# A change to a kernel

A Trainium2 kernel in Tile. Each change is traced through the code before it is run; then its result is given, and at the end why.

## The inputs

The reference program's inputs, by name, type and shape:

~~~text
x: float32 [64, 256, 256]
adj: float32 [256, 256]
L0_gnn_W1: float32 [512, 256]
L0_gnn_b1: float32 [256]
L0_gnn_W2: float32 [256, 1]
L0_gnn_b2: float32 [1]
L0_gnn_Wa: float32 [256, 256]
L0_gnn_ba: float32 [256]
L0_gnn_Wm: float32 [256, 256]
L0_gnn_bm: float32 [256]
L0_gnn_beta1: float32 []
L0_gnn_beta2: float32 []
L0_gnn_beta3: float32 []
L1_gnn_W1: float32 [512, 256]
L1_gnn_b1: float32 [256]
L1_gnn_W2: float32 [256, 1]
L1_gnn_b2: float32 [1]
L1_gnn_Wa: float32 [256, 256]
L1_gnn_ba: float32 [256]
L1_gnn_Wm: float32 [256, 256]
L1_gnn_bm: float32 [256]
L1_gnn_beta1: float32 []
L1_gnn_beta2: float32 []
L1_gnn_beta3: float32 []
L2_gnn_W1: float32 [256, 256]
L2_gnn_W2: float32 [256]
L2_gnn_b2: float32 [1]
L2_gnn_bias2: float32 [256]
L3_gnn_W1: float32 [512, 256]
L3_gnn_b1: float32 [256]
L3_gnn_W2: float32 [256, 1]
L3_gnn_b2: float32 [1]
L3_gnn_Wa: float32 [256, 256]
L3_gnn_ba: float32 [256]
L3_gnn_Wm: float32 [256, 256]
L3_gnn_bm: float32 [256]
L3_gnn_beta1: float32 []
L3_gnn_beta2: float32 []
L3_gnn_beta3: float32 []
~~~

## The kernel

This version passes the check below.

~~~python
from contextlib import ExitStack
import concourse.bass as bass
import concourse.tile as tile
from concourse import mybir
from concourse.masks import make_identity
from concourse._compat import with_exitstack
FP = mybir.dt.float32
I32 = mybir.dt.int32
AF = mybir.ActivationFunctionType
ALU = mybir.AluOpType
AX = mybir.AxisListType
P = 128
B, N, D = 64, 256, 256
GNN = ("L0_gnn_", "L1_gnn_", "L3_gnn_")
LAST = GNN[2]
LEFT = 64
REST, DIAGONAL, BLOCKS = 0, 1, 5
EARLY = slice(0, BLOCKS + 16)
LATE = slice(BLOCKS + 16, BLOCKS + 32)
REST_OF_IT = 99
FAST = [(k, 0, i) for k in range(2) for i in range(4)] + [(0, 1, 0), (0, 1, 1)]
FETCHED = [(1, 1, i) for i in range(4)] + [(0, 1, 2), (0, 1, 3)]
ORDER = (
    [(k, 0, i) for i in range(4) for k in range(2)],
    [(0, 1, 0), (1, 1, 0), (1, 1, 1), (0, 1, 1), (1, 1, 2), (1, 1, 3), (0, 1, 2), (0, 1, 3)],
)
VEC = {}
for _l in GNN:
    for _n in ("b1", "W2", "ba", "bm"):
        VEC[_l + _n] = len(VEC)
VEC["L2_gnn_W2"] = len(VEC)
SCA = {}
for _l in GNN:
    for _n in ("b2", "beta1", "beta2", "beta3"):
        SCA[_l + _n] = len(SCA)
SCA["L2_gnn_b2"] = len(SCA)
def blk(c):
    return slice(c * P, (c + 1) * P)
def quarter(q):
    return slice(q * 64, (q + 1) * 64)
class Scratch:
    def __init__(self, t):
        self.t, self.used = t, 0
    def tile(self, shape, dtype, name):
        n = 1
        for x in shape[1:]:
            n *= x
        t = self.t[0 : shape[0], self.used : self.used + n]
        self.used += n
        return t if len(shape) == 2 else t.rearrange("p (x y) -> p x y", y=shape[2])
@with_exitstack
def adj_seq_kernel(ctx: ExitStack, tc: tile.TileContext, a: dict, out: bass.AP):
    nc = tc.nc
    mm = nc.tensor.matmul
    const = ctx.enter_context(tc.tile_pool(name="const", bufs=1))
    ident = const.tile([P, P], FP, name="ident")
    make_identity(nc, ident)
    adj = const.tile([P, 2, N], FP, name="adj")
    nc.sync.dma_start(out=adj, in_=a["adj"].rearrange("(c p) v -> p c v", p=P))
    vecs = const.tile([P, len(VEC), 2], FP, name="vecs")
    nc.scalar.dma_start(out=vecs, in_=a["vecs"])
    scas = const.tile([P, len(SCA)], FP, name="scas")
    nc.scalar.dma_start(out=scas, in_=a["scas"].partition_broadcast(P))
    def row(name, source):
        t = const.tile([P, D], FP, name=name)
        nc.scalar.dma_start(out=t, in_=source.partition_broadcast(P))
        return t
    def vec(name, c):
        return vecs[:, VEC[name], c : c + 1]
    def sca(name):
        return scas[:, SCA[name] : SCA[name] + 1]
    bias2 = row("bias2", a["L2_gnn_bias2"])
    w1, wa, wm, b1row, w2row, zbias = {}, {}, {}, {}, {}, {}
    for l in GNN:
        w1[l] = const.tile([P, 2, 2, D], FP, name=l + "w1")
        for k in range(2):
            nc.sync.dma_start(
                out=w1[l][:, :, k, :], in_=a[l + "W1"][k * D : k * D + D].rearrange("(c p) e -> p c e", p=P)
            )
        b1row[l] = row(l + "b1row", a["rows"][VEC[l + "b1"]])
        w2row[l] = row(l + "w2row", a["rows"][VEC[l + "W2"]])
        for kept, n, beta in ((wm, "Wm", "beta3"), (wa, "Wa", "beta2")):
            kept[l] = const.tile([P, 2, D], FP, name=l + n)
            nc.sync.dma_start(out=kept[l], in_=a[l + n].rearrange("(c p) e -> p c e", p=P))
            nc.gpsimd.tensor_scalar(kept[l], kept[l], sca(l + beta), None, ALU.mult)
        zbias[l] = const.tile([P, 2], FP, name=l + "zbias")
        zb = const.tile([P, 2], FP, name=l + "zb")
        nc.vector.tensor_scalar(zb, vecs[:, VEC[l + "ba"], :], sca(l + "beta2"), None, ALU.mult)
        nc.vector.scalar_tensor_tensor(
            zbias[l], vecs[:, VEC[l + "bm"], :], sca(l + "beta3"), zb, ALU.mult, ALU.add
        )
    zbrow = row("zbrow", a["rows"][VEC[LAST + "ba"]])
    halfb2 = {}
    for l in GNN:
        halfb2[l] = const.tile([P, 1], FP, name=l + "halfb2")
        nc.vector.tensor_scalar(halfb2[l], sca(l + "b2"), 0.5, None, ALU.mult)
    twob2 = const.tile([P, 1], FP, name="twob2")
    nc.vector.tensor_scalar(twob2, sca("L2_gnn_b2"), 2.0, None, ALU.mult)
    ones = const.tile([P, P], FP, name="ones")
    nc.gpsimd.memset(ones, 1.0)
    w2q = const.tile([P, 2, D + 1], FP, name="w2q")
    nc.sync.dma_start(out=w2q[:, :, 0:D], in_=a["L2_gnn_W1T"].rearrange("(c p) e -> p c e", p=P))
    qb = const.tile([P, 2, P], FP, name="qb")
    halves = (slice(0, 64), slice(64, P))
    def counts(pool, pc):
        mask = pool.tile([P, 2, N], FP, name="mask")
        nc.vector.tensor_scalar(mask, adj, 0.0, None, ALU.not_equal)
        nc.gpsimd.affine_select(
            out=mask, in_=mask, compare_op=ALU.not_equal, fill=0.0, base=0,
            pattern=[[P, 2], [-1, N]], channel_multiplier=1,
        )
        upto = pool.tile([P, 8, 64], FP, name="upto")
        flat = mask.rearrange("p m v -> p (m v)")
        nc.vector.tensor_tensor_scan(upto.rearrange("p s v -> p (s v)"), flat, flat, 0.0, ALU.add, ALU.bypass)
        past = pool.tile([P, 8], FP, name="past")
        nc.vector.memset(past, 0.0)
        nc.vector.tensor_copy(past[:, 1:8], upto[:, 0:7, 63])
        deg = pool.tile([P, 8], FP, name="deg")
        nc.vector.tensor_tensor(deg, upto[:, :, 63], past, ALU.subtract)
        lower = pool.tile([P, P], FP, name="lower")
        same = pool.tile([P, P], FP, name="same")
        other = pool.tile([P, P], FP, name="other")
        for t in (lower, same, other):
            nc.gpsimd.memset(t, 0.0)
        for h in halves:
            nc.gpsimd.affine_select(
                out=lower[h, h], in_=ones[h, h], compare_op=ALU.is_gt, fill=0.0, base=0,
                pattern=[[1, 64]], channel_multiplier=-1,
            )
            nc.gpsimd.tensor_copy(same[h, h], ones[h, h])
        nc.gpsimd.tensor_copy(other[0:1, 64:P], ones[0:1, 64:P])
        t = pc()
        mm(out=t[:, 0:8], lhsT=lower, rhs=deg, start=True, stop=True)
        mm(out=t[:, 8:16], lhsT=same, rhs=deg, start=True, stop=True)
        first = pool.tile([P, 8], FP, name="first")
        nc.vector.tensor_copy(first, t[:, 0:8])
        last = pool.tile([P, 8], FP, name="last")
        nc.vector.tensor_tensor(last, first, deg, ALU.add)
        over = pool.tile([P, 8], FP, name="over")
        nc.vector.tensor_scalar(over, t[:, 8:16], -128.0, 0.0, ALU.add, ALU.max)
        begin = pool.tile([P, 9], FP, name="begin")
        nc.vector.memset(begin, 0.0)
        nc.vector.tensor_tensor_scan(begin[:, 1:9], over, over, 0.0, ALU.add, ALU.bypass)
        t = pc()
        mm(out=t[:, 0:1], lhsT=other, rhs=begin[:, 8:9], start=True, stop=True)
        nc.vector.tensor_scalar(begin, begin, t[:, 0:1], None, ALU.add)
        number = pool.tile([P, 8, 64], FP, name="number")
        shift = pool.tile([P, 8], FP, name="shift")
        nc.vector.tensor_tensor(shift, first, past, ALU.subtract)
        nc.vector.tensor_tensor(number, upto, shift.unsqueeze(2).to_broadcast([P, 8, 64]), ALU.add)
        nc.vector.tensor_tensor(number, number, mask.rearrange("p m (s v) -> p (m s) v", v=64), ALU.mult)
        return first, last, begin, number
    many = const.tile([1, 1], I32, name="many")
    with tc.tile_pool(name="pc", bufs=2, space=bass.MemoryType.PSUM) as pc, tc.tile_pool(name="cnt", bufs=1) as cnt:
        begin = counts(cnt, lambda: pc.tile([P, 16], FP, tag="pc", name="pc"))[2]
        end = pc.tile([1, 1], FP, name="end")
        mm(out=end, lhsT=ident[:, P - 1 : P], rhs=begin[:, 8:9], start=True, stop=True)
        nc.vector.tensor_scalar(many, end, float(LEFT), None, ALU.is_gt)
        bmrow = cnt.tile([P, D], FP, name="bmrow")
        nc.scalar.dma_start(out=bmrow, in_=a["rows"][VEC[LAST + "bm"]].partition_broadcast(P))
        nc.vector.tensor_scalar(zbrow, zbrow, sca(LAST + "beta2"), None, ALU.mult)
        nc.vector.scalar_tensor_tensor(zbrow, bmrow, sca(LAST + "beta3"), zbrow, ALU.mult, ALU.add)
        w2n = cnt.tile([P, 2, D], FP, name="w2n")
        nc.sync.dma_start(out=w2n, in_=a["L2_gnn_W1"].rearrange("(c p) e -> p c e", p=P))
        t = pc.tile([P, 2], FP, name="qt")
        for m in range(2):
            for c in range(2):
                mm(out=t[:, m : m + 1], lhsT=w2n[:, c, blk(m)], rhs=vec("L2_gnn_W2", c), start=c == 0, stop=c == 1)
        nc.vector.tensor_copy(w2q[:, :, D], t)
        for c in range(2):
            nc.vector.tensor_scalar(qb[:, c, :], ones, w2q[:, c, D : D + 1], None, ALU.mult)
    too_many = nc.values_load(
        many, min_val=0, max_val=1, skip_runtime_bounds_check_because="a comparison's result is 0 or 1"
    )
    def open_pools(stack):
        pool = lambda name, bufs, **k: stack.enter_context(tc.tile_pool(name=name, bufs=bufs, **k))
        k = dict(fm=pool("fm", 2), wk=pool("wk", 2), one=pool("one", 1))
        k["ps"] = pool("ps", 5, space=bass.MemoryType.PSUM)
        k["ga"] = pool("ga", 3, space=bass.MemoryType.PSUM)
        return k
    def stages(pools):
        fm, wk, one, ps, ga = (pools[k] for k in ("fm", "wk", "one", "ps", "ga"))
        def psum():
            return ps.tile([P, 2, 256], FP, tag="ps", name="ps")
        def product(o, lhs, rhs):
            for m in range(2):
                for c in range(2):
                    mm(out=o[:, m, :], lhsT=lhs[:, c, blk(m)], rhs=rhs[:, c, :], start=c == 0, stop=c == 1)
        def flip(o, src):
            for m in range(2):
                for c in range(2):
                    nc.tensor.transpose(o[:, m, blk(c)], src[:, c, blk(m)], ident)
        def hT_tile(st):
            return one.tile([P, 2, 2, N], FP, tag="hT" + st["side"], name="hT")
        def h_tile(st, g):
            return fm.tile([P, 2, D], FP, tag=f"h{g}" + st["side"], name=f"h{g}")
        def load(st):
            st["h"] = []
            st["hT"] = hT_tile(st)
            for g in range(2):
                h = h_tile(st, g)
                b = st["b"] + g
                nc.sync.dma_start(out=h, in_=a["x"][bass.ds(b, 1)].rearrange("b (c p) d -> p (b c) d", p=P))
                nc.sync.dma_start(
                    out=st["hT"][:, :, g, :], in_=a["xT"][bass.ds(b, 1)].rearrange("b (c p) n -> p (b c) n", p=P)
                )
                st["h"].append(h)
        def mixed(st, l):
            mT = one.tile([P, 2, 2, N], FP, tag="mT" + st["side"], name="mT")
            for g in range(2):
                t = psum()
                product(t, st["h"][g], adj)
                nc.vector.tensor_tensor(mT[:, :, g, :], t, st["hT"][:, :, g, :], ALU.mult)
                yield 0
            st["mT"] = mT
        def kept(st, l):
            hb = one.tile([P, 2, 2, N], FP, tag="hb", name="hb")
            for i in range(2):
                if l == LAST:
                    for m in range(2):
                        nc.vector.scalar_tensor_tensor(
                            hb[:, i, m, :], st["h"][i][:, m, :], sca(l + "beta1"), zbrow, ALU.mult, ALU.add
                        )
                else:
                    nc.gpsimd.tensor_scalar(
                        hb[:, i], st["hT"][:, i], sca(l + "beta1"), zbias[l][:, i : i + 1], ALU.mult, ALU.add
                    )
            return hb
        def finish(st, l):
            sa, mT = st["sa"], st["mT"]
            few_scores = l == GNN[1]
            hb = kept(st, l)
            aT = one.tile([P, 2, 2, N], FP, tag="aT", name="aT")
            for g in range(2):
                t = psum()
                product(t, st["h"][g], sa[:, :, g, :])
                nc.scalar.copy(aT[:, :, g, :], t)
                yield g if few_scores else 1
            if l == LAST:
                for g in range(2):
                    z = psum()
                    for m in range(2):
                        for j, (w, y) in enumerate(((wm[l], mT), (wa[l], aT))):
                            for c in range(2):
                                mm(out=z[:, m, :], lhsT=y[:, c, g, blk(m)], rhs=w[:, c, :],
                                   start=j == 0 and c == 0, stop=j == 1 and c == 1)
                        yield m * (1 + g)
                    o = h_tile(st, g)
                    nc.vector.tensor_tensor(o, hb[:, g], z, ALU.add)
                    nc.sync.dma_start(
                        out=out[bass.ds(st["b"] + g, 1)].rearrange("b (c p) d -> p (b c) d", p=P), in_=o
                    )
                return
            hT = hT_tile(st)
            for m in range(2):
                z = psum()
                for j, (w, y) in enumerate(((wm[l], mT), (wa[l], aT))):
                    for c in range(2):
                        mm(out=z, lhsT=w[:, c, blk(m)], rhs=y[:, c], start=j == 0 and c == 0, stop=j == 1 and c == 1)
                    if j == 0:
                        yield 0
                nc.vector.tensor_tensor(hT[:, m], hb[:, m], z, ALU.add)
                yield m if few_scores else 1 + m
            st["hT"] = hT
            st["h"] = []
            for g in range(2):
                t = psum()
                flip(t, hT[:, :, g, :])
                h = h_tile(st, g)
                nc.scalar.copy(h, t)
                st["h"].append(h)
                yield g if few_scores else 1
        def attention(st):
            hT = st["hT"]
            f, e, eT = [], [], []
            hb = one.tile([P, 2, 2, N], FP, tag="hb", name="hb")
            logits = one.tile([P, 2, 2, N], FP, tag="mT" + st["side"], name="logits")
            own = one.tile([P, 2, 2], FP, tag="own_f", name="own_f")
            rows = psum()
            for c in range(2):
                mm(out=rows, lhsT=qb[:, c, :], rhs=hT[:, c], start=c == 0, stop=c == 1)
            for g in range(2):
                f.append(one.tile([P, 2, D + 2], FP, tag=f"f{g}", name=f"f{g}"))
                nc.gpsimd.memset(f[g][:, :, D + 1 : D + 2], 1.0)
                e.append(one.tile([P, 2, N], FP, tag=f"e{g}", name=f"e{g}"))
                for m in range(2):
                    t = psum().rearrange("p a b -> p (a b)")
                    for c in range(2):
                        mm(out=t[:, 0 : D + 1], lhsT=hT[:, c, g, blk(m)], rhs=w2q[:, c, :], start=c == 0, stop=c == 1)
                    nc.vector.tensor_scalar(own[:, g, m : m + 1], t[:, D : D + 1], twob2, None, ALU.add)
                    nc.scalar.copy(f[g][:, m, 0 : D + 1], t[:, 0 : D + 1])
                    nc.gpsimd.tensor_tensor(hb[:, g, m, :], st["h"][g][:, m, :], bias2, ALU.add)
                    yield 0
                for m in range(2):
                    nc.scalar.activation(
                        logits[:, g, m, :], rows[:, g, :], AF.Identity, bias=own[:, g, m : m + 1]
                    )
            for g in range(2):
                top = one.tile([P, 2], FP, tag=f"top{g}", name="top")
                nc.vector.scalar_tensor_tensor(e[g], logits[:, g], 0.01, logits[:, g], ALU.mult, ALU.max)
                for m in range(2):
                    nc.vector.tensor_tensor_reduce(
                        out=logits[:, g, m, :], in0=e[g][:, m, :], in1=adj[:, m, :], scale=-1.0, scalar=3.0e38,
                        op0=ALU.add, op1=ALU.min, accum_out=top[:, m : m + 1],
                    )
                for m in range(2):
                    nc.scalar.activation(
                        e[g][:, m, :], logits[:, g, m, :], AF.Exp, bias=top[:, m : m + 1], scale=-1.0
                    )
                yield 1 + 2 * g
            st["h"] = []
            for g in range(2):
                t = psum()
                flip(t, e[g])
                eT.append(logits[:, g])
                nc.scalar.copy(eT[g], t)
                yield 1
                h = h_tile(st, g)
                for m in range(2):
                    t = psum().rearrange("p a b -> p (a b)")
                    for c in range(2):
                        mm(out=t[:, 0 : D + 2], lhsT=eT[g][:, c, blk(m)], rhs=f[g][:, c, :], start=c == 0, stop=c == 1)
                    r = one.tile([P, 1], FP, tag="r", name="r")
                    nc.vector.reciprocal(r, t[:, D + 1 : D + 2])
                    nc.vector.scalar_tensor_tensor(h[:, m, :], t[:, 0:D], r, hb[:, g, m, :], ALU.mult, ALU.add)
                    yield g * m
                st["h"].append(h)
            hT = hT_tile(st)
            for g in range(2):
                t = psum()
                flip(t, st["h"][g])
                nc.scalar.copy(hT[:, :, g, :], t)
                yield 1
            st["hT"] = hT
        return dict(psum=psum, product=product, load=load, mixed=mixed, finish=finish, attention=attention)
    def few(stack):
        pools = open_pools(stack)
        wk, one, ga = pools["wk"], pools["one"], pools["ga"]
        s = stages(pools)
        psum, mixed, finish, attention, load = (s[k] for k in ("psum", "mixed", "finish", "attention", "load"))
        pick = one.tile([P, 2, 8, P], FP, name="pick")
        gu = one.tile([P, 2, 8, 64], FP, name="gu")
        gva = one.tile([P, 2, 8, 64], FP, name="gva")
        picko = one.tile([P, 4, P], FP, name="picko")
        guo = one.tile([P, 2, P], FP, name="guo")
        gvo = one.tile([P, N], FP, name="gvo")
        ids_u = one.tile([P, len(FETCHED)], I32, name="ids_u")
        ids_v = one.tile([P, len(FETCHED)], I32, name="ids_v")
        left_u = one.tile([P, 1], I32, name="left_u")
        left_v = one.tile([P, 1], I32, name="left_v")
        tables = stack.enter_context(tc.tile_pool(name="tables", bufs=1, space=bass.MemoryType.DRAM))
        diag = one.tile([P, 2, N], FP, name="diag")
        nc.gpsimd.affine_select(
            out=diag, in_=adj, compare_op=ALU.is_equal, fill=0.0, base=0, pattern=[[P, 2], [-1, N]], channel_multiplier=1
        )
        nc.gpsimd.tensor_scalar(diag, diag, 0.5, None, ALU.mult)
        def edges():
            scratch = Scratch(one.tile([P, len(FAST) * 2 * D], FP, tag="preb", name="scratch"))
            flat = lambda: psum().rearrange("p a b -> p (a b)")
            first, last, begin, number = counts(scratch, flat)
            place = scratch.tile([P, P], FP, name="place")
            nc.gpsimd.iota(place, [[1, P]], base=0, channel_multiplier=0, allow_small_or_imprecise_dtypes=True)
            place1 = scratch.tile([P, P], FP, name="place1")
            nc.gpsimd.iota(place1, [[1, P]], base=1, channel_multiplier=0, allow_small_or_imprecise_dtypes=True)
            every = lambda t: t.unsqueeze(1).to_broadcast([P, 8, P])
            each = lambda t, n=P: t.unsqueeze(2).to_broadcast([P, 8, n])
            since = scratch.tile([P, 8, P], FP, name="since")
            until = scratch.tile([P, 8, P], FP, name="until")
            nc.vector.tensor_tensor(since, every(place), each(first), ALU.is_ge)
            nc.vector.tensor_tensor(until, every(place), each(last), ALU.is_lt)
            for k, h in enumerate(halves):
                nc.vector.tensor_tensor(pick[h, k], since[h], until[h], ALU.mult)
            for m in range(2):
                t = psum().rearrange("p a (b e) -> p (a b) e", e=P)
                ms = slice(4 * m, 4 * m + 4)
                for i in range(4):
                    for k, h in enumerate(halves):
                        mm(out=t[halves[1 - k], i, :], lhsT=number[h, 4 * m + i, :], rhs=pick[h, k, 4 * m + i, :],
                           start=True, stop=True)
                for k in range(2):
                    o = halves[1 - k]
                    nc.vector.tensor_tensor(
                        pick[o, k, ms], t[o], place1[o].unsqueeze(1).to_broadcast([64, 4, P]), ALU.is_equal
                    )
            lo = scratch.tile([P, 8], FP, name="lo")
            hi = scratch.tile([P, 8], FP, name="hi")
            for t, x in ((lo, first), (hi, last)):
                nc.vector.tensor_scalar(t, x, -128.0, 0.0, ALU.add, ALU.max)
                nc.vector.tensor_tensor(t, t, begin[:, 0:8], ALU.add)
            for t, i in ((place, 0), (place1, 1)):
                nc.gpsimd.iota(
                    t, [[0, P // LEFT], [1, LEFT]], base=i, channel_multiplier=0, allow_small_or_imprecise_dtypes=True
                )
            nc.vector.tensor_tensor(since, every(place), each(lo), ALU.is_ge)
            nc.vector.tensor_tensor(until, every(place), each(hi), ALU.is_lt)
            nc.vector.tensor_tensor(since, since, until, ALU.mult)
            for m in range(2):
                nc.vector.tensor_tensor(picko[:, m, :], since[:, 4 * m, :], since[:, 4 * m + 1, :], ALU.add)
                for i in (2, 3):
                    nc.vector.tensor_tensor(picko[:, m, :], picko[:, m, :], since[:, 4 * m + i, :], ALU.add)
            over = scratch.tile([P, 8, 64], FP, name="over")
            nc.vector.tensor_scalar(over, number, 128.0, None, ALU.is_gt)
            nc.vector.tensor_scalar(number, number, -128.0, None, ALU.add)
            nc.vector.tensor_tensor(number, number, each(begin[:, 0:8], 64), ALU.add)
            nc.vector.tensor_tensor(number, number, over, ALU.mult)
            t = flat()
            for i in range(4):
                for m in range(2):
                    mm(out=t[halves[i % 2], blk(i // 2)], lhsT=number[:, 4 * m + i, :], rhs=since[:, 4 * m + i, :],
                       start=m == 0, stop=m == 1)
            for m in range(2):
                nc.vector.tensor_tensor(picko[:, 2 + m, :], t[:, blk(m)], place1, ALU.is_equal)
            v0 = scratch.tile([P, 4], FP, name="v0")
            nc.gpsimd.iota(v0, [[64, 4]], base=0, channel_multiplier=0, allow_small_or_imprecise_dtypes=True)
            for k, h in enumerate(halves):
                for m in range(2):
                    ms = slice(4 * m, 4 * m + 4)
                    t = psum().rearrange("p a (b e) -> p (a b) e", e=P)
                    w = psum()[:, 0, :].rearrange("p (b v) -> p b v", v=64)
                    for i in range(4):
                        nc.tensor.transpose(t[:, i, :], pick[:, k, 4 * m + i, :], ident)
                        mm(out=w[:, i, :], lhsT=pick[h, k, 4 * m + i, :], rhs=adj[h, m, quarter(i)], start=True, stop=True)
                    nc.scalar.copy(gu[:, k, ms, :], t[:, :, h])
                    q = 4 * k + 2 * m
                    gv = until[:, q : q + 2, :].rearrange("p a (c v) -> p (a c) v", v=64)
                    nc.scalar.copy(gv, t[:, :, halves[1 - k]])
                    nc.vector.scalar_tensor_tensor(gva[:, k, ms, :], gv, 0.5, w, ALU.mult, ALU.mult)
                    here = [b for b in FETCHED if b[:2] == (k, m)]
                    if here:
                        i, n = here[0][2], len(here)
                        f = FETCHED.index(here[0])
                        for b, x, ids in ((P * m + 64 * k, gu[:, k, ms, :], ids_u), (None, gv, ids_v)):
                            y = since[:, 0:2, :].rearrange("p a (c v) -> p (a c) v", v=64)
                            nc.vector.tensor_tensor(
                                y, x, place[:, 0:64].unsqueeze(1).to_broadcast([P, 4, 64]), ALU.mult
                            )
                            r = scratch.tile([P, 4], FP, name="r")
                            nc.vector.tensor_reduce(r, y, AX.X, ALU.add)
                            o = ids[:, f : f + n]
                            if b is None:
                                nc.vector.tensor_tensor(o, r[:, i : i + n], v0[:, i : i + n], ALU.add)
                            else:
                                nc.vector.tensor_scalar(o, r[:, i : i + n], float(b), None, ALU.add)
            t = psum().rearrange("p a (b e) -> p (a b) e", e=P)
            w = flat()
            for m in range(4):
                nc.tensor.transpose(t[:, m, :], picko[:, m, :], ident)
            for m in range(2):
                mm(out=w[:, 0:N], lhsT=picko[:, m, :], rhs=adj[:, m, :], start=m == 0, stop=m == 1)
            nc.scalar.copy(guo, t[:, 0:2, :])
            gv = scratch.tile([P, N], FP, name="gv")
            nc.scalar.copy(gv, t[:, 2:4, :].rearrange("p a b -> p (a b)"))
            nc.vector.scalar_tensor_tensor(gvo, gv, 0.5, w[:, 0:N], ALU.mult, ALU.mult)
            nodes, y = (since[:, 2 * i : 2 * i + 2, :].rearrange("p a b -> p (a b)") for i in (1, 2))
            nc.gpsimd.iota(nodes, [[1, N]], base=0, channel_multiplier=0, allow_small_or_imprecise_dtypes=True)
            for x, ids in ((guo.rearrange("p a b -> p (a b)"), left_u), (gv, left_v)):
                nc.vector.tensor_tensor(y, x, nodes, ALU.mult)
                r = scratch.tile([P, 1], FP, name="r")
                nc.vector.tensor_reduce(r, y, AX.X, ALU.add)
                for g, h in enumerate(halves):
                    nc.vector.tensor_scalar(ids[h], r[h], 2.0, float(g), ALU.mult, ALU.add)
        def before(st, l):
            hT = st["hT"]
            pu = one.tile([P, 2, 2, D], FP, tag="pu" + st["side"], name="pu")
            pv = one.tile([P, 2, 2, D], FP, tag="pv" + st["side"], name="pv")
            pre = one.tile([P, len(FAST), 2 * D], FP, tag="pre" + st["side"], name="pre")
            flat = lambda t: t.rearrange("p m g d -> p m (g d)")
            order = [(m, g) for m in range(2) for g in range(2)]
            if l == LAST:
                order = [(m, g) for g in range(2) for m in range(2)]
            st["tables"] = [
                tables.tile([N, 2 * D], FP, tag="table" + t + st["side"], name="table" + t) for t in "uv"
            ]
            def group(k, m):
                here = [FAST.index(b) for b in FAST if b[:2] == (k, m)]
                return here[0] if here else None, len(here)
            def rows_v(k, m):
                f, n = group(k, m)
                for j in range(2 if n else 0):
                    nc.sync.dma_start(
                        out=pre[halves[1 - k], f + j : f + n : 2], in_=flat(pv)[halves[j], 0 : n // 2]
                    )
            for m, g in order:
                t = psum()
                for c in range(2):
                    mm(out=t, lhsT=hT[:, c, g, blk(m)], rhs=w1[l][:, c], start=c == 0, stop=c == 1)
                nc.scalar.copy(pu[:, m, g, :], t[:, 0, :])
                nc.vector.tensor_tensor(pv[:, m, g, :], t[:, 1, :], b1row[l], ALU.add)
                for k, h in enumerate(halves):
                    f, n = group(k, m)
                    if n:
                        nc.scalar.copy(
                            pre[h, f : f + n, g * D : g * D + D], t[h, 0:1, :].to_broadcast([64, n, D])
                        )
                if g == 1 and m == 0:
                    for rows, x in zip(st["tables"], (pu, pv)):
                        nc.sync.dma_start(out=rows[blk(m)], in_=flat(x)[:, m])
                yield 2
            rows_v(0, 0)
            for rows, x in zip(st["tables"], (pu, pv)):
                nc.sync.dma_start(out=rows[blk(1)], in_=flat(x)[:, 1])
            for k, m in ((1, 0), (0, 1), (1, 1)):
                rows_v(k, m)
            st["pu"], st["pv"], st["pre"] = pu, pv, pre
            yield REST_OF_IT
            yield from mixed(st, l)
        def scores(st, l):
            pu, pv, pre = st["pu"], st["pv"], st["pre"]
            raw = wk.tile([P, LATE.stop], FP, tag="raw", name="raw")
            val = wk.tile([P, LATE.stop], FP, tag="val", name="val")
            rm = one.tile([P, 2, 8, 2, 64], FP, tag="rm", name="rm")
            ro = one.tile([P, N], FP, tag="ro", name="ro")
            st["val"], st["rm"], st["ro"] = val, rm, ro
            def rated(t, i):
                junk = wk.tile([P, D], FP, tag="junk", name="junk")
                nc.vector.scalar_tensor_tensor(
                    junk, t, 0.0, w2row[l], ALU.max, ALU.mult, accum_out=raw[:, i : i + 1]
                )
            def both(t, *cols):
                for g in range(2):
                    rated(t[:, g, :], cols[g])
            def tile_():
                return ga.tile([P, 2, D], FP, tag="ga", name="ga")
            def scaled(o, x, i, n):
                nc.gpsimd.tensor_tensor(o, x, val[:, i : i + n].unsqueeze(2).to_broadcast(list(x.shape)), ALU.mult)
            own = one.tile([P, 2, 2, D], FP, tag="own", name="own")
            nc.gpsimd.tensor_tensor(own, pu, pv, ALU.add)
            left = one.tile([P, D], FP, tag="left", name="left")
            fetched = one.tile([P, len(FETCHED), 2, D], FP, tag="fetched", name="fetched")
            fetches = []
            for ids_l, ids, rows, op in zip((left_u, left_v), (ids_u, ids_v), st["tables"], (ALU.bypass, ALU.add)):
                fetches.append((left, rows.rearrange("n (g d) -> (n g) d", g=2), ids_l, op))
                for f in range(len(FETCHED)):
                    fetches.append((fetched[:, f].rearrange("p g d -> p (g d)"), rows, ids[:, f : f + 1], op))
            def fetch(n):
                for to, rows, ids, op in fetches[:n]:
                    nc.gpsimd.indirect_dma_start(
                        out=to, out_offset=None, in_=rows,
                        in_offset=bass.IndirectOffsetOnAxis(ap=ids, axis=0), compute_op=op,
                    )
                del fetches[:n]
            for m in range(2):
                for n, block in enumerate(ORDER[m]):
                    k, _, i = block
                    if block in FAST:
                        t = tile_()
                        x = pre[:, FAST.index(block)]
                        mm(out=t, lhsT=pick[:, k, 4 * m + i, :], rhs=x, start=True, stop=True)
                    else:
                        t = fetched[:, FETCHED.index(block)]
                    col = BLOCKS + 16 * m + 4 * k
                    both(t, col + i, col + 8 + i)
                    if m == 0 and n in (2, 4):
                        both(own[:, n // 4], DIAGONAL + n - 2, DIAGONAL + n - 1)
                    if m == 0 and n == 7:
                        rated(left, REST)
                    fetch(2 if n < 6 else 1)
                    if m == 1 and n == 6:
                        early(st)
                    yield
                new = LATE if m else EARLY
                nc.scalar.activation(val[:, new], raw[:, new], AF.Tanh, bias=halfb2[l], scale=0.5)
                nc.scalar.add(val[:, new], val[:, new], 1.0)
                if m == 0:
                    scaled(ro.unsqueeze(1), gvo.unsqueeze(1), REST, 1)
                for g in range(2):
                    for k in range(2):
                        ms = slice(4 * m, 4 * m + 4)
                        col = BLOCKS + 16 * m + 8 * g + 4 * k
                        if m == 1:
                            scaled(rm[:, k, ms, g, :], gva[:, k, ms, :], col, 4)
                        else:
                            for i in range(4):
                                nc.scalar.mul(rm[:, k, i, g, :], gva[:, k, i, :], val[:, col + i : col + i + 1])
        def early(st):
            val, ro = st["val"], st["ro"]
            sa = one.tile([P, 2, 2, N], FP, tag="sa", name="sa")
            sides = [psum(), psum()]
            for m in range(2):
                for g, h in enumerate(halves):
                    mm(out=sides[g][:, m, :], lhsT=guo[h, m, :], rhs=ro[h, :], start=True, stop=True)
            for m in range(2):
                for g in range(2):
                    c = DIAGONAL + 2 * m + g
                    nc.vector.scalar_tensor_tensor(
                        sa[:, m, g, :], diag[:, m, :], val[:, c : c + 1], sides[g][:, m, :], ALU.mult, ALU.add
                    )
            st["sa"] = sa
        def spread(st, l):
            rm, sa = st["rm"], st["sa"]
            for m in range(2):
                t = psum()
                for i in range(4):
                    for k, h in enumerate(halves):
                        mm(out=t[h, :, quarter(i)], lhsT=gu[:, k, 4 * m + i, :], rhs=rm[:, k, 4 * m + i],
                           start=True, stop=True)
                nc.vector.tensor_tensor(sa[:, m], sa[:, m], t, ALU.add)
            yield 2
        def after(st, l):
            yield 2
            yield from spread(st, l)
            yield from finish(st, l)
        def stream(side, starts):
            sts = [{"b": b, "side": side} for b in starts]
            load(sts[0])
            short = [before(sts[0], GNN[0])]
            for i, st in enumerate(sts):
                yield short, scores(st, GNN[0])
                yield [after(st, GNN[0]), before(st, GNN[1])], scores(st, GNN[1])
                yield [after(st, GNN[1]), attention(st), before(st, GNN[2])], scores(st, GNN[2])
                short = [after(st, GNN[2])]
                if i + 1 < len(sts):
                    load(sts[i + 1])
                    short.append(before(sts[i + 1], GNN[0]))
            yield short, None
        def steps(short):
            for g in short:
                yield from g
        def beside(heavy, light):
            for n in light:
                for _ in range(n):
                    if next(heavy, heavy) is heavy:
                        break
            for _ in heavy:
                pass
        one_, two = stream("a", range(0, B, 4)), stream("b", range(2, B, 4))
        a_, b_ = next(one_), next(two)
        for _ in steps(a_[0]):
            pass
        edges()
        while a_[1] is not None:
            beside(a_[1], steps(b_[0]))
            a_ = next(one_)
            beside(b_[1], steps(a_[0]))
            b_ = next(two)
        for _ in steps(b_[0]):
            pass
    def many_edges(stack):
        pools = open_pools(stack)
        wk, ga = pools["wk"], pools["ga"]
        hidp = stack.enter_context(tc.tile_pool(name="hid", bufs=8))
        s = stages(pools)
        psum, product = s["psum"], s["product"]
        sel = {}
        for l in GNN:
            sel[l] = pools["one"].tile([P, 2, 63], FP, name=l + "sel")
            nc.gpsimd.memset(sel[l], 0.0)
            for c in range(2):
                nc.vector.tensor_copy(sel[l][:, c, 31:32], vec(l + "W2", c))
        def all_scores(st, l):
            st["sa"] = pools["one"].tile([P, 2, 2, N], FP, tag="sa", name="sa")
            for g in range(2):
                hT = st["hT"][:, :, g, :]
                t = psum()
                product(t, w1[l][:, :, 0, :], hT)
                pu = wk.tile([P, 2, N], FP, tag="pu", name="pu")
                for c in range(2):
                    nc.scalar.activation(pu[:, c, :], t[:, c, :], AF.Identity, bias=vec(l + "b1", c))
                t = psum()
                product(t, w1[l][:, :, 1, :], hT)
                pv = wk.tile([P, 2, N], FP, tag="pv", name="pv")
                nc.vector.tensor_copy(pv, t)
                acc = ga.tile([P, 2, N], FP, tag="ga", name="acc")
                n = 0
                for i in range(32):
                    for k in range(2):
                        for q in range(4):
                            r = 32 * q + i
                            hid = hidp.tile([P, 2, N], FP, tag="hid", name="hid")
                            for c in range(2):
                                b = pu[:, k, c * P + r : c * P + r + 1]
                                if n % 5 in (1, 3):
                                    nc.scalar.activation(hid[:, c, :], pv[:, k, :], AF.Relu, bias=b)
                                else:
                                    nc.vector.tensor_scalar(hid[:, c, :], pv[:, k, :], b, 0.0, ALU.add, ALU.max)
                            n += 1
                            mm(out=acc[32 * q : 32 * q + 32], lhsT=sel[l][:, k, 31 - i : 63 - i], rhs=hid,
                               start=i == 0 and k == 0, stop=i == 31 and k == 1)
                x = wk.tile([P, 2, N], FP, tag="x", name="x")
                nc.scalar.activation(x, acc, AF.Sigmoid, bias=sca(l + "b2"))
                nc.vector.tensor_tensor(st["sa"][:, :, g, :], x, adj, ALU.mult)
        with tc.For_i(0, B, 2) as b0:
            st = {"b": b0, "side": "a"}
            s["load"](st)
            for l in GNN:
                if l == LAST:
                    for _ in s["attention"](st):
                        pass
                for _ in s["mixed"](st, l):
                    pass
                all_scores(st, l)
                for _ in s["finish"](st, l):
                    pass
    with tc.If(too_many > 0) as branch:
        with ExitStack() as stack:
            many_edges(stack)
    with branch.Else():
        with ExitStack() as stack:
            few(stack)
def kernel(**inputs):
    import numpy as np
    import concourse.bacc as bacc
    from concourse.bass_utils import run_bass_kernel_spmd
    given = {k: np.asarray(v) for k, v in inputs.items()}
    laid = {k: given[k] for k in ("x", "adj", "L2_gnn_bias2", "L2_gnn_W1")}
    laid["xT"] = given["x"].transpose(0, 2, 1)
    for l in GNN:
        for n in ("W1", "Wa", "Wm"):
            laid[l + n] = given[l + n]
    laid["L2_gnn_W1T"] = given["L2_gnn_W1"].T
    laid["rows"] = np.stack([given[k].reshape(D) for k in VEC])
    laid["vecs"] = laid["rows"].reshape(-1, 2, P).transpose(2, 0, 1)
    laid["scas"] = np.concatenate([given[k].reshape(1) for k in SCA])
    nc = bacc.Bacc("TRN2", target_bir_lowering=False, num_devices=1)
    arrays, aps = {}, {}
    for k, v in laid.items():
        v = np.ascontiguousarray(v)
        arrays[f"in_{k}_dram"] = v
        aps[k] = nc.dram_tensor(f"in_{k}_dram", v.shape, mybir.dt.from_np(v.dtype), kind="ExternalInput").ap()
    out = nc.dram_tensor("out_0_dram", (B, N, D), FP, kind="ExternalOutput").ap()
    with tile.TileContext(nc) as tc:
        adj_seq_kernel(tc, aps, out)
    r = run_bass_kernel_spmd(nc, [arrays], core_ids=[0])
    return r.results[0]["out_0_dram"]
~~~

## The check

Each version is built for the chip and then run in the instruction-level simulator with its race detector on. The run must end, and the outputs must be finite and agree with the reference within bounds. A version can fail by a data race, a semaphore race, a deadlock, NaN or inf, wrong values, a read of memory that it has not written, or a refusal by the build. The simulator fills memory that was never written with NaN and refuses most reads of bytes that still belong to an earlier tile. Tile gives a tile its slot at its first write; tiles of one tag take their slots in the order in which the code first writes them, while other ready work may be reordered; a deadlock over slots is found when the kernel is built.

## Change 1, to the kernel above

~~~diff
--- before.py
+++ after.py
@@ -17,13 +17,10 @@
 REST, DIAGONAL, BLOCKS = 0, 1, 5
 EARLY = slice(0, BLOCKS + 16)
 LATE = slice(BLOCKS + 16, BLOCKS + 32)
-REST_OF_IT = 99
+REST_OF_IT = (99, 99)
 FAST = [(k, 0, i) for k in range(2) for i in range(4)] + [(0, 1, 0), (0, 1, 1)]
 FETCHED = [(1, 1, i) for i in range(4)] + [(0, 1, 2), (0, 1, 3)]
-ORDER = (
-    [(k, 0, i) for i in range(4) for k in range(2)],
-    [(0, 1, 0), (1, 1, 0), (1, 1, 1), (0, 1, 1), (1, 1, 2), (1, 1, 3), (0, 1, 2), (0, 1, 3)],
-)
+COPIES = {0: (4, 2, 1, 0), 1: (6, 2, 1, 0), 3: (8, 2, 0, 1)}
 VEC = {}
 for _l in GNN:
     for _n in ("b1", "W2", "ba", "bm"):
@@ -269,7 +266,7 @@
                 h = h_tile(st, g)
                 nc.scalar.copy(h, t)
                 st["h"].append(h)
-                yield g if few_scores else 1
+                yield (0 if few_scores else 1), 1
         def attention(st):
             hT = st["hT"]
             f, e, eT = [], [], []
@@ -308,7 +305,12 @@
                         e[g][:, m, :], logits[:, g, m, :], AF.Exp, bias=top[:, m : m + 1], scale=-1.0
                     )
                 yield 1 + 2 * g
-            st["h"] = []
+            st["h"], st["hT"] = [], hT_tile(st)
+            def flip_h(g):
+                t = psum()
+                flip(t, st["h"][g])
+                nc.scalar.copy(st["hT"][:, :, g, :], t)
+            st["flip"] = flip_h
             for g in range(2):
                 t = psum()
                 flip(t, e[g])
@@ -323,15 +325,10 @@
                     r = one.tile([P, 1], FP, tag="r", name="r")
                     nc.vector.reciprocal(r, t[:, D + 1 : D + 2])
                     nc.vector.scalar_tensor_tensor(h[:, m, :], t[:, 0:D], r, hb[:, g, m, :], ALU.mult, ALU.add)
-                    yield g * m
+                    if (g, m) == (1, 0):
+                        flip_h(0)
+                    yield 0
                 st["h"].append(h)
-            hT = hT_tile(st)
-            for g in range(2):
-                t = psum()
-                flip(t, st["h"][g])
-                nc.scalar.copy(hT[:, :, g, :], t)
-                yield 1
-            st["hT"] = hT
         return dict(psum=psum, product=product, load=load, mixed=mixed, finish=finish, attention=attention)
     def few(stack):
         pools = open_pools(stack)
@@ -481,21 +478,20 @@
                         out=pre[halves[1 - k], f + j : f + n : 2], in_=flat(pv)[halves[j], 0 : n // 2]
                     )
             for m, g in order:
+                if l == LAST and (m, g) == (1, 0):
+                    st["flip"](1)
                 t = psum()
                 for c in range(2):
                     mm(out=t, lhsT=hT[:, c, g, blk(m)], rhs=w1[l][:, c], start=c == 0, stop=c == 1)
                 nc.scalar.copy(pu[:, m, g, :], t[:, 0, :])
                 nc.vector.tensor_tensor(pv[:, m, g, :], t[:, 1, :], b1row[l], ALU.add)
-                for k, h in enumerate(halves):
-                    f, n = group(k, m)
-                    if n:
-                        nc.scalar.copy(
-                            pre[h, f : f + n, g * D : g * D + D], t[h, 0:1, :].to_broadcast([64, n, D])
-                        )
+                if m == 0:
+                    h = halves[0]
+                    nc.scalar.copy(pre[h, 0:4, g * D : g * D + D], t[h, 0:1, :].to_broadcast([64, 4, D]))
                 if g == 1 and m == 0:
                     for rows, x in zip(st["tables"], (pu, pv)):
                         nc.sync.dma_start(out=rows[blk(m)], in_=flat(x)[:, m])
-                yield 2
+                yield 1 - m if l != LAST else 0, 1
             rows_v(0, 0)
             for rows, x in zip(st["tables"], (pu, pv)):
                 nc.sync.dma_start(out=rows[blk(1)], in_=flat(x)[:, 1])
@@ -519,8 +515,6 @@
             def both(t, *cols):
                 for g in range(2):
                     rated(t[:, g, :], cols[g])
-            def tile_():
-                return ga.tile([P, 2, D], FP, tag="ga", name="ga")
             def scaled(o, x, i, n):
                 nc.gpsimd.tensor_tensor(o, x, val[:, i : i + n].unsqueeze(2).to_broadcast(list(x.shape)), ALU.mult)
             own = one.tile([P, 2, 2, D], FP, tag="own", name="own")
@@ -539,39 +533,45 @@
                         in_offset=bass.IndirectOffsetOnAxis(ap=ids, axis=0), compute_op=op,
                     )
                 del fetches[:n]
-            for m in range(2):
-                for n, block in enumerate(ORDER[m]):
-                    k, _, i = block
-                    if block in FAST:
-                        t = tile_()
-                        x = pre[:, FAST.index(block)]
-                        mm(out=t, lhsT=pick[:, k, 4 * m + i, :], rhs=x, start=True, stop=True)
-                    else:
-                        t = fetched[:, FETCHED.index(block)]
-                    col = BLOCKS + 16 * m + 4 * k
-                    both(t, col + i, col + 8 + i)
-                    if m == 0 and n in (2, 4):
-                        both(own[:, n // 4], DIAGONAL + n - 2, DIAGONAL + n - 1)
-                    if m == 0 and n == 7:
-                        rated(left, REST)
-                    fetch(2 if n < 6 else 1)
-                    if m == 1 and n == 6:
-                        early(st)
-                    yield
-                new = LATE if m else EARLY
-                nc.scalar.activation(val[:, new], raw[:, new], AF.Tanh, bias=halfb2[l], scale=0.5)
-                nc.scalar.add(val[:, new], val[:, new], 1.0)
+            def tile_scores(t, k, m, i):
+                col = BLOCKS + 16 * m + 4 * k + i
+                both(t, col, col + 8)
+            def rated_all(cols, m):
+                nc.scalar.activation(val[:, cols], raw[:, cols], AF.Tanh, bias=halfb2[l], scale=0.5)
+                nc.scalar.add(val[:, cols], val[:, cols], 1.0)
                 if m == 0:
                     scaled(ro.unsqueeze(1), gvo.unsqueeze(1), REST, 1)
                 for g in range(2):
                     for k in range(2):
                         ms = slice(4 * m, 4 * m + 4)
-                        col = BLOCKS + 16 * m + 8 * g + 4 * k
-                        if m == 1:
-                            scaled(rm[:, k, ms, g, :], gva[:, k, ms, :], col, 4)
-                        else:
-                            for i in range(4):
-                                nc.scalar.mul(rm[:, k, i, g, :], gva[:, k, i, :], val[:, col + i : col + i + 1])
+                        scaled(rm[:, k, ms, g, :], gva[:, k, ms, :], BLOCKS + 16 * m + 8 * g + 4 * k, 4)
+            def made():
+                for n, (k, m, i) in enumerate(FAST):
+                    t = ga.tile([P, 2, D], FP, tag="ga", name="ga")
+                    mm(out=t, lhsT=pick[:, k, 4 * m + i, :], rhs=pre[:, n], start=True, stop=True)
+                    tile_scores(t, k, m, i)
+                    fetch(2)
+                    if n in COPIES:
+                        rows_u(st, *COPIES[n])
+                    if n in (2, 4):
+                        both(own[:, n // 4], DIAGONAL + n - 2, DIAGONAL + n - 1)
+                    if n == 7:
+                        rated(left, REST)
+                        rated_all(EARLY, 0)
+                    yield
+            def got():
+                for f, block in enumerate(FETCHED):
+                    tile_scores(fetched[:, f], *block)
+                    if f == 4:
+                        early(st)
+                    yield
+            return made(), got(), lambda: rated_all(LATE, 1)
+        def rows_u(st, f, n, k, m):
+            h = halves[k]
+            nc.scalar.copy(
+                st["pre"][h, f : f + n],
+                st["pu"][h, m].rearrange("p g d -> p (g d)").unsqueeze(1).to_broadcast([64, n, 2 * D]),
+            )
         def early(st):
             val, ro = st["val"], st["ro"]
             sa = one.tile([P, 2, 2, N], FP, tag="sa", name="sa")
@@ -595,9 +595,9 @@
                         mm(out=t[h, :, quarter(i)], lhsT=gu[:, k, 4 * m + i, :], rhs=rm[:, k, 4 * m + i],
                            start=True, stop=True)
                 nc.vector.tensor_tensor(sa[:, m], sa[:, m], t, ALU.add)
-            yield 2
+            yield 1 if l == GNN[1] else 2
         def after(st, l):
-            yield 2
+            yield 1
             yield from spread(st, l)
             yield from finish(st, l)
         def stream(side, starts):
@@ -605,9 +605,9 @@
             load(sts[0])
             short = [before(sts[0], GNN[0])]
             for i, st in enumerate(sts):
-                yield short, scores(st, GNN[0])
-                yield [after(st, GNN[0]), before(st, GNN[1])], scores(st, GNN[1])
-                yield [after(st, GNN[1]), attention(st), before(st, GNN[2])], scores(st, GNN[2])
+                yield short, (st, GNN[0])
+                yield [after(st, GNN[0]), before(st, GNN[1])], (st, GNN[1])
+                yield [after(st, GNN[1]), attention(st), before(st, GNN[2])], (st, GNN[2])
                 short = [after(st, GNN[2])]
                 if i + 1 < len(sts):
                     load(sts[i + 1])
@@ -617,12 +617,17 @@
             for g in short:
                 yield from g
         def beside(heavy, light):
+            made, got, end = scores(*heavy)
             for n in light:
-                for _ in range(n):
-                    if next(heavy, heavy) is heavy:
-                        break
-            for _ in heavy:
-                pass
+                p, f = n if isinstance(n, tuple) else (n, 0)
+                while p > 0 or f > 0:
+                    for tiles in [made] * (p > 0) + [got] * (f > 0):
+                        next(tiles, None)
+                    p, f = p - 1, f - 1
+            for tiles in (made, got):
+                for _ in tiles:
+                    pass
+            end()
         one_, two = stream("a", range(0, B, 4)), stream("b", range(2, B, 4))
         a_, b_ = next(one_), next(two)
         for _ in steps(a_[0]):
~~~

### Trace

1. The hunks in order.
 - `REST_OF_IT` becomes `(99, 99)`, `ORDER` goes, and `COPIES` maps tile number to `(f, n, k, m)`.
 - `finish` flips yield pairs such as `(0, 1)` or `(1, 1)`.
 - `attention` makes its `hT` tile early (tag `hT`+side), flips g=0 inside the g=1 loop, and leaves g=1 to `st["flip"]`.
 - `before` calls `st["flip"](1)` for `LAST`, copies u rows only into `pre[0:64, 0:4]` itself, and yields pairs.
 - `scores` becomes a plain function that returns `made()`, `got()` and a closing lambda. `rows_u` fills the other u rows of `pre`.
 - `spread` and `after` yield other counts, `stream` yields `(st, l)`, and `beside` drives two generators.

2. Are all the `pre` rows written before the matmul that reads them? `FAST` indices 0-3 are (0,0,i), 4-7 are (1,0,i), and 8-9 are (0,1,0) and (0,1,1).
 - `before` writes `pre[0:64, 0:4]` for both g under `if m == 0`.
 - Tile n=0 calls `rows_u(st, 4, 2, 1, 0)`, which fills `pre[64:128, 4:6]` from `pu[64:128, 0]`. n=1 fills 6:8, and n=3 fills `pre[0:64, 8:10]` from `pu[0:64, 1]`.
 - The first reads are n=4, n=6 and n=8, all later in the code. `rows_v` still writes the opposite halves.
 - Source `[64, 512]` is broadcast to `[64, 2, 512]`, the shape of the destination. This is an SBUF to SBUF copy on ScalarE, which may do it.

3. Does the late flip of g=1 come before its readers in `few`? For `LAST` the order is (0,0), (1,0), (0,1), (1,1).
 - The first block reads `hT[:, c, 0]`, written by `flip_h(0)`, which ran at (g, m) = (1, 0) when `st["h"]` already held g=0.
 - `st["flip"](1)` runs before block (1,0), and g=1 is first read at (0,1).
 - `attention` has ended by then, so `st["h"][1]` exists. The g=1 reads in `few` are covered.

4. `many_edges` also runs `attention`, and nothing there calls `st["flip"]`. Its `mixed` then reads `st["hT"][:, :, 1, :]`, which is unwritten. This bites only if `too_many` is 1. The adjacency data is not printed, so it stays a conditional fault.

5. Is `rm`, one slot shared by both streams, read before the next tile is written? `after` yields 1, so one made step runs. The next light step runs `spread`, which emits all reads of the old `rm`. The new `rm` is first written at n=7 in `rated_all(EARLY, 0)`, so the order is sound whenever the light list starts with `after`.

6. Next, the fetches. The list has 14 entries:
 - 0 is left from table u; 1-6 are `fetched[:, 0..5]` from table u with bypass;
 - 7 is left from table v; 8-13 are `fetched[:, 0..5]` from table v with add.

 `made` calls `fetch(2)` per tile, so n=0 issues 0 and 1, n=1 issues 2 and 3, n=4 issues 8 and 9, and n=6 issues 12 and 13. `got` step f reads `fetched[:, f]` and needs entry 8+f. Steps 0 and 1 therefore need five made tiles, steps 2 and 3 need six, and steps 4 and 5 need seven. Step 4 also calls `early`, which reads `val` and `ro`, written only at n=7, so it needs eight. Nothing in `got` enforces this; only the light counts do.

7. A middle trip: b at L0 beside `[after(a, L0), before(a, L1)]`.
 - Yields are 1, 2, then 1, 1 from the aT products, then 0, 1, 0, 2 from the z halves: eight made tiles before any pair.
 - The two flips give (1,1) twice, so made is 10 and got is 2. `before` gives four more got steps.

 Every got step follows its fetches.

8. A and b at L1 and L3. With `few_scores` at L1's `after`, `spread` yields 1. The counts are 1+1, then 0+1 from aT, then 0, 0, 0, 1 from the z halves: four made tiles. The flips then give `(0, 1)` twice, and the first got step comes after four made tiles, or entries 0-7.

 The yields printed for `finish` are `yield g if few_scores else 1` for aT (0, 1), and `yield 0` and `yield m` for z (0, 0, 0, 1). The sum 1+1+1+1 is 4. Entry 8 is issued at n=4, the fifth tile, so the add to `fetched[:, 0]` would follow its read. The light of `[after(L1), ...]` therefore also looks too short.

9. The first trip decides earlier. `a_` and `b_` are taken, only `steps(a_[0])` is drained, `edges()` runs, and then `beside(a_[1], steps(b_[0]))` starts. The light is `[before(b, L0)]` alone, with no `after` in front. Its yields are `yield 1 - m if l != LAST else 0, 1`, which parses as a pair: (1,1), (1,1), (0,1), (0,1), then (99,99).
 - Light 1: made n=0 issues entries 0 and 1; got f=0 reads `fetched[:, 0]` with only the u row in it.
 - Light 2: made n=1 issues 2 and 3; got f=1 reads u only.
 - Light 3: got f=2 reads `fetched[:, 2]`, entry 3, u only.
 - Light 4: got f=3 reads `fetched[:, 3]`, whose first write is entry 4, not yet issued.
 - (99,99): made n=2, then got f=4 calls `early`, whose matmul takes `rhs=ro[h, :]` and whose vector op takes `val`. Neither has been written for this tile; both are first written at n=7.

10. Could Tile put these reads after the later writes? Tile keeps the order of the code's conflicting accesses to a tile: a read traced before a write is a write-after-read dependency, so the DMA waits for the read. `fetched` is a fresh tile here and nothing zeroes it. `ro` and `val` do not even have a slot at that read, since a slot is given at the first write.

11. Ranking. The first beside on every run reads `fetched[:, 3]`, `ro` and `val` before anything writes them, whatever the schedule. The stale u-only scores would give wrong values as well, but the unwritten reads stop the run or the build first. Depending on where it is noticed, it might surface as NaN or as a refusal by the builder. The `many_edges` gap is secondary. The forecast is a failure by a read of memory never written.

Verdict before the run: it reads memory that it has not written, or goes out of bounds (chance of passing: 4 in 100).

### Result

The version read memory that it had not written, or went out of bounds.

~~~text
RuntimeError: Attempt to read data for sbuf tensor ro_7061 (id: 1677) accessed memory that's uninitialized
~~~

## Trying a fix

Step 9 found it: `ro_7061` (id 1677) is the `ro` that `early` reads at `got` step 4 after three `made` tiles, before its write at n=7. Repair: `got` must pull tiles to step 6's counts, whatever the light yields. Step 4's missing flip gets mended too.

~~~diff
--- before.py
+++ after.py
@@ -546,4 +546,5 @@
                         ms = slice(4 * m, 4 * m + 4)
                         scaled(rm[:, k, ms, g, :], gva[:, k, ms, :], BLOCKS + 16 * m + 8 * g + 4 * k, 4)
+            ran = []
             def made():
                 for n, (k, m, i) in enumerate(FAST):
@@ -559,12 +560,16 @@
                         rated(left, REST)
                         rated_all(EARLY, 0)
+                    ran.append(n)
                     yield
-            def got():
+            def got(tiles):
                 for f, block in enumerate(FETCHED):
+                    while len(ran) < (5, 5, 6, 6, 8, 8)[f]:
+                        next(tiles)
                     tile_scores(fetched[:, f], *block)
                     if f == 4:
                         early(st)
                     yield
-            return made(), got(), lambda: rated_all(LATE, 1)
+            tiles = made()
+            return tiles, got(tiles), lambda: rated_all(LATE, 1)
         def rows_u(st, f, n, k, m):
             h = halves[k]
@@ -692,4 +697,5 @@
                     for _ in s["attention"](st):
                         pass
+                    st["flip"](1)
                 for _ in s["mixed"](st, l):
                     pass
~~~

Every `got` step now follows both fetches of its row, and `early` follows the writes of `val` and `ro`. Pulling tiles early could write `rm` or `sa` before the other stream's last reads, but lists that begin with `after` pass `spread` and the aT products before their first pair, and the first trip has no older tile. PSUM stays within five `ps` slots. A second fault hidden in the late flip or the copies remains the main risk. Chance of passing: 84 in 100.

The patched version passed the check.

The run confirms the new order on the path that the check takes: `got` makes the missing tiles before each of its steps. The patch cures the fault and keeps the change, but where the pairs ask for fewer tiles, their pacing gives way: in the first trip five tiles are made at once. The `st["flip"](1)` line is not proven, since the failing read lay in the other branch, `few`. The patched version was not run on a chip.

## Why change 1 failed

The deciding rule comes from the code: `early(st)` may run only after `rated_all(EARLY, 0)`, and a `got` step only after both fetches of its row. The former single loop kept both: `early` came at `m == 1 and n == 6`, after the `m == 0` pass had written `val` and `ro` and issued all the fetches. A chip would be harmed too: by the code, stale SBUF bytes enter `sa` (not run).

The trace in hindsight. Step 9 decided it, and its counts, with those of steps 6, 7 and 8, recompute correctly.

Step 10's "do not even have a slot at that read" did not stop the build: the message reports the simulator attempting that read of `ro`. The result thus settles step 11's doubt, since it was neither a builder refusal nor NaN. Step 11's "on every run" is too wide: `beside` is called only in the `few` branch.

Step 8's stale `fetched[:, 0]` is real by the code. It was not reached in the failing run, and the patched version removes it, because `got` makes the fifth tile before its first step.

Step 4's gap in `many_edges` is closed in the patched version by the added flip, but neither result tests it: the check's data takes the `few` branch.

To carry over. When one ordered loop is split into two generators driven by counts from other work, trace every driver, the first `beside` with only `before` and the longer list of step 8 alike, and check that each consumer step comes after the producer steps that write its bytes.
